# A change to a kernel

A Trainium2 kernel in raw Bass. Each change is traced through the code before it is run; then its result is given, and at the end why.

## The inputs

From the reference program:

~~~python
kernel_name = 'mk_xattn_ffn_d1_seqx_r2_80f759'
_drawn_inputs = setup_inputs
def setup_inputs(seed: int=0):
    np.random.seed(seed)
    _w = jnp.asarray
    def _rec_inputs():
        import jax
        import jax.numpy as jnp
        _rk = jax.random.key(seed)
        x = -0.000125 + 0.9999 * jax.random.normal(jax.random.fold_in(_rk, 1), (8, 100, 512), jnp.float32)
        _lenS = 100 - jax.random.randint(jax.random.fold_in(_rk, 7), (8,), 0, max(1, 100 // 4) + 1, jnp.int32)
        _lenS2 = 722 - jax.random.randint(jax.random.fold_in(_rk, 8), (8,), 0, max(1, 722 // 4) + 1, jnp.int32)
        _ctx_1024P = jax.random.normal(jax.random.fold_in(_rk, 11), (8, 16, 512), jnp.float32)
        _ctx_1024c = jax.random.dirichlet(jax.random.fold_in(_rk, 511), 0.3 * jnp.ones((16,), jnp.float32), (8, 722))
        _ctx_1024t = jnp.einsum('bsk,bkd->bsd', _ctx_1024c, _ctx_1024P)
        _ctx_1024t = _ctx_1024t * jax.lax.rsqrt(jnp.mean(jnp.square(_ctx_1024t)) + 1e-12) * 0.953939
        ctx_1024 = -1.78809e-06 + 0.0312453 * (_ctx_1024t + 0.3 * jax.random.normal(jax.random.fold_in(_rk, 611), (8, 722, 512), jnp.float32))
        return (x, ctx_1024)
    x, ctx_1024 = _rec_inputs()
    def _L0_xattn_setup():
        import jax, jax.numpy as jnp
        import numpy as np
        E, T, H, F = (16, 1024, 512, 2048)
        key = jax.random.key(seed)
        kx, k1, k2, k3 = jax.random.split(key, 4)
        s = 1.0 / np.sqrt(H)
        return {'x': jax.random.normal(kx, (E, T, H), dtype=jnp.float32), 'w1': jax.random.normal(k1, (E, F, H), dtype=jnp.float32) * s, 'v1': jax.random.normal(k2, (E, F, H), dtype=jnp.float32) * s, 'w2': jax.random.normal(k3, (E, F, H), dtype=jnp.float32) * s}
    _L0_xattn_all = _L0_xattn_setup()
    _L0_xattn_in = {k: v for k, v in _L0_xattn_all.items() if k in ()}
    del _L0_xattn_all
    def _L0_ffn_setup():
        import jax, jax.numpy as jnp
        import numpy as np
        B, S, D, F, E = (2, 1024, 512, 1024, 16)
        key = jax.random.key(seed)
        k = jax.random.split(key, 4)
        scale1 = float(np.sqrt(2.0 / D))
        scale2 = float(np.sqrt(2.0 / F))
        return {'h': jax.random.normal(k[0], (B, S, D), dtype=jnp.float32), 'router_w': jax.random.normal(k[1], (D, E), dtype=jnp.float32) * (1.0 / np.sqrt(D)), 'w1': jax.random.normal(k[2], (E, D, F), dtype=jnp.float32) * scale1, 'b1': jnp.zeros((E, F), dtype=jnp.float32), 'w2': jax.random.normal(k[3], (E, F, D), dtype=jnp.float32) * scale2, 'b2': jnp.zeros((E, D), dtype=jnp.float32)}
    _L0_ffn_all = _L0_ffn_setup()
    _L0_ffn_in = {k: v for k, v in _L0_ffn_all.items() if k in ('router_w', 'w1', 'b1', 'w2', 'b2')}
    del _L0_ffn_all
    return {'x': x, 'ctx_1024': ctx_1024, 'L0_ffn_router_w': _L0_ffn_in['router_w'], 'L0_ffn_w1': _L0_ffn_in['w1'], 'L0_ffn_b1': _L0_ffn_in['b1'], 'L0_ffn_w2': _L0_ffn_in['w2'], 'L0_ffn_b2': _L0_ffn_in['b2']}
def setup_inputs(seed=0):
    import zlib
    import numpy as np
    out = dict(_drawn_inputs(seed))
    spreads = {'L0_ffn_b1': (0.0, 0.416), 'L0_ffn_b2': (0.0, 0.407)}
    factors = {}
    for name, (base, spread) in spreads.items():
        noise = np.random.default_rng([zlib.crc32(name.encode()), seed]).standard_normal(out[name].shape)
        drawn = base * np.exp(spread * noise) if base else spread * noise
        out[name] = jnp.asarray(drawn.astype(out[name].dtype))
    for name, factor in factors.items():
        out[name] = (out[name] * factor).astype(out[name].dtype)
    return out
~~~

## The kernel

This version passes the check below. Parts that the changes do not touch are left out, as marked.

~~~python
from contextlib import ExitStack
import numpy as np
import concourse.bass as bass
from concourse import mybir
F32 = mybir.dt.float32
I32 = mybir.dt.int32
U32 = mybir.dt.uint32
ALU = mybir.AluOpType
ACT = mybir.ActivationFunctionType
AX = mybir.AxisListType
P = 128
NB, T, D, S = 8, 100, 512, 722
E, F = 16, 1024
TOK = NB * T
KD = D // P
KF = F // P
SC = -(-S // P)
CW = [min(P, S - P * c) for c in range(SC)]
XS, CS = 96, 80
SA = 3 * P
XR = 3
U = 32
Q = 4
ROW = P + 4
EARLY = 4
RING = 8
NT = TOK // U - 1
FIX = 5
EB = FIX + 1
NU = 48
MOST = E + (TOK - E) // U
KH = KF // 2
SLOTS = 5
PART = 3 * D
WL = KD * F
EPS = 1e-5
FAR = float(1 << 16)
C_ID, C_NH = 0, P
C_ONE = C_NH + 1
C_TRI = C_ONE + P
C_EM = C_TRI + T
C_HS = C_EM + E
C_OFF = C_HS + E
C_THR = C_OFF + E
C_NU = C_THR + NT + 1
C_TC = C_NU + NU
C_TW = C_TC + P
C_FAR = C_TW + NB
C_SEL = C_FAR + 1
C_ALL = C_SEL + P
def shape_constants():
    c = np.zeros((P, C_ALL), np.float32)
    p, e = np.arange(P), np.arange(E)
    c[:, C_ID:C_ID + P] = np.eye(P)
    c[:, C_NH] = -0.5
    c[:, C_ONE:C_ONE + P] = 1
    c[:, C_TRI:C_TRI + T] = p[:, None] < np.arange(T)
    c[:, C_EM:C_EM + E] = e - E
    c[:, C_OFF:C_OFF + E] = U * (e < EARLY)
    c[:, C_THR:C_THR + NT + 1] = U * np.arange(NT + 1)
    c[:, C_THR] = -1
    c[:, C_NU:C_NU + NU] = np.arange(NU)
    c[:, C_TC:C_TC + P] = p % U
    c[:, C_TW:C_TW + NB] = Q * (p[:, None] + T * np.arange(NB)) - FAR
    c[:, C_FAR] = FAR + p // U
    c[0:Q, C_SEL:C_SEL + P] = p[0:Q, None] == np.arange(P) // U
    return c
def build(nc, x, ctx_main, ctx_rest, ctxT_a, ctxT_b, router, w1, b1, w2, b2, consts, out):
    rows = nc.dram_tensor("rows", (TOK, Q * ROW), F32).ap()
    rows_q = rows.rearrange("n (j c) -> (n j) c", c=ROW)
    out_q = out.rearrange("b t (j d) -> (b t j) d", j=Q)
    with ExitStack() as stack:
        def sb(name, shape, dt=F32):
            return stack.enter_context(nc.sbuf_tensor(name, shape, dt))
        def sem(name):
            return stack.enter_context(nc.semaphore(name))
        def sems(name, n):
            return [sem(f"{name}{i}") for i in range(n)]
        W_early = sb("W_early", [P, SLOTS - 1, 2 * WL])
        area = sb("area", [P, 6 * PART])
        first_area = sb("first_area", [P, XR * D + D + KD * E])
        con = sb("con", [P, C_ALL])
        b1s, b2s = sb("b1s", [P, E, KF]), sb("b2s", [P, E, P])
        rc = sb("rc", [P, KD, E])
        xnT = sb("xnT", [P, KD, T])
        hidT = sb("hidT", [P, SC, T])
        xw = sb("xw", [T, 2, Q, ROW])
        x2T = sb("x2T", [P, KD, T])
        grow = sb("grow", [P, RING, ROW])
        res = sb("res", [P, P])
        unit = sb("unit", [P, 3 * KF * U])
        tb, rb, xT, rT = (sb(n, [P, P]) for n in ("tb", "rb", "xT", "rT"))
        tab_e, lin = sb("tab_e", [P, EARLY], U32), sb("lin", [P, NU], U32)
        idx = [sb(f"idx{i}", [P, 1], U32) for i in range(Q)]
        at = [sb(f"at{i}", [P, 1], U32) for i in range(2)]
        ends, border = sb("ends", [P, E + 1], I32), sb("border", [P, 2 * SLOTS + E + 1], I32)
        bn_x, ag_x, ve_x, rs_x = sb("bn_x", [T, 6]), sb("ag_x", [T, 2]), sb("ve_x", [T, 1]), sb("rs_x", [T, 1])
        bn_t, ag_t, ve_t = sb("bn_t", [T, 6]), sb("ag_t", [T, 2]), sb("ve_t", [T, 1])
        top, cand, who = sb("top", [T, 1]), sb("cand", [T, E]), sb("who", [T, 1])
        zt, gate, blank = (sb(n, [T, 1]) for n in ("zt", "gate", "blank"))
        hot_all, rank_tmp, rank = sb("hot_all", [T, NB, E]), sb("rank_tmp", [T, E]), sb("rank", [T, 1])
        over_tmp, quot_all, rest_all = sb("over_tmp", [T, NT]), sb("quot_all", [T, NB]), sb("rest_all", [T, NB])
        w_e, e_hot = sb("w_e", [T, EB]), sb("e_hot", [T, EB, EARLY])
        is_e, s_all, w_all, u_all = (sb(n, [T, NB]) for n in ("is_e", "s_all", "w_all", "u_all"))
        pad_now = sb("pad_now", [P, EARLY])
        n2, units, cinc, base = sb("n2", [P, E]), sb("units", [P, E]), sb("cinc", [P, E]), sb("base", [P, E])
        xin = first_area[:, 0:XR * D].rearrange("p (r d) -> p r d", r=XR)
        xn_all = first_area[:, XR * D:XR * D + D]
        xn = xn_all[0:T]
        hb0 = [unit[:, KH * U * i:KH * U * i + KH * U] for i in range(2)]
        hb = [unit[:, KH * U * (2 + i):KH * U * (3 + i)] for i in range(2)]
        hT = unit[:, 4 * KH * U:6 * KH * U].rearrange("p (c t) -> p c t", c=KF)
        tok_e = unit[0:T, 0:EB * P].rearrange("p (b q) -> p b q", b=EB)
        y = first_area[:, D:D + Q * P]
        tok_all = first_area[0:T, XR * D - NB * P + D:XR * D + D].rearrange("p (b q) -> p b q", b=NB)
        over = first_area[:, 0:E * (NT + 1)].rearrange("p (e n) -> p e n", e=E)
        rw = first_area[:, XR * D + D:XR * D + D + KD * E].rearrange("p (k e) -> p k e", k=KD)
        W = [W_early[:, s] for s in range(SLOTS - 1)] + [area[:, 0:2 * WL]]
        W1 = [w[:, 0:WL].rearrange("p (k f) -> p k f", k=KD) for w in W]
        W2 = [w[:, WL:2 * WL].rearrange("p (c d) -> p c d", c=KF) for w in W]
        def ctxT_part(n):
            at0, w = PART * (n % 3), (SA, S - SA)[n % 2]
            return area[:, at0:at0 + KD * w].rearrange("p (k s) -> p k s", k=KD)
        def ctx_part(n):
            at0 = PART * (3 + n % 3)
            return area[:, at0:at0 + PART].rearrange("p (c d) -> p c d", c=3)
        b2r = W_early[0:Q, SLOTS - 2, 0:E * P]
        plan_hid = hidT[:, :, :].rearrange("p c t -> p (c t)")
        u_hot = plan_hid[0:T, 0:NB * NU].rearrange("p (b n) -> p b n", b=NB)
        hot_base = plan_hid[0:T, NB * NU:NB * NU + NB * E].rearrange("p (b e) -> p b e", b=NB)
        ident, neg_half, ones = con[:, C_ID:C_ID + P], con[0:T, C_NH:C_NH + 1], con[:, C_ONE:C_ONE + P]
        tri, e_low = con[0:T, C_TRI:C_TRI + T], con[0:T, C_EM:C_EM + E]
        hot_sum = con[0:T, C_HS:C_HS + E]
        off, thr = con[:, C_OFF:C_OFF + E], con[:, C_THR:C_THR + NT + 1]
        u_row, t_row = con[0:T, C_NU:C_NU + NU], con[0:T, C_TC:C_TC + P]
        tok_w, far_col = con[0:T, C_TW:C_TW + NB], con[:, C_FAR:C_FAR + 1]
        spread = con[0:Q, C_SEL:C_SEL + P]
        bank = [stack.enter_context(nc.psum_tensor(f"bank{i}", [P, 512], F32)) for i in range(8)]
        p_xa, p_xb, p_att, p_t, p_two, p_lg, p_h, p_y = bank
        p_b2 = (p_y, p_h, p_two, p_att)
        p_hh, p_r = (p_h[:, 0:P], p_two[:, 0:P]), p_xb[:, 320:320 + P]
        p_lin, p_e = p_lg[:, 256:256 + NU], p_two[:, 384:384 + EARLY]
        p_rk, p_cnt, p_rc = p_lg[:, 64:64 + E], p_lg[:, 128:128 + E], p_lg[:, 192:192 + E]
        s_con0, s_con, s_bias = sem("s_con0"), sem("s_con"), sem("s_bias")
        s_x, s_T, s_C = sems("s_x_in", XR), sems("s_T", 3), sems("s_C", 3)
        s_b2r, s_b2ps, s_b2, s_r = sem("s_b2r"), sem("s_b2ps"), sem("s_b2"), sem("s_r")
        s_w = [sems(f"s_w{i}_", 4) for i in range(SLOTS)]
        s_row, s_er = sems("s_row", 2), sems("s_er", EARLY)
        s_g, s_done = sems("s_g", RING), sems("s_done", 2)
        s_xnps, s_xps, s_x2ps, s_lgps, s_rkps = sem("s_xnps"), sems("s_xps", 2), sem("s_x2ps"), sem("s_lgps"), sem("s_rkps")
        s_att0, s_att, s_rcps, s_cnt = sem("s_att0"), sem("s_att"), sem("s_rcps"), sem("s_cnt")
# ... lines 152 to 160 left out
        s_plan, s_ends, s_blank = sem("s_plan"), sem("s_ends"), sem("s_blank")
        s_tab_e, s_lin = sem("s_tab_e"), sem("s_lin")
        s_tb0, s_tb, s_xT, s_res = sem("s_tb0"), sem("s_tb"), sem("s_xT"), sem("s_res")
        s_h, s_hc, s_hb, s_act = sems("s_h", 2), sems("s_hc", 2), sems("s_hb", 2), sems("s_act", 2)
        s_y, s_yo, s_yfree, s_idx, s_at, s_rows = (sem(n) for n in ("s_y", "s_yo", "s_yfree", "s_idx", "s_at", "s_rows"))
        s_apart_p = sem("s_apart_p")
        block = stack.enter_context(nc.Block())
        def t_count(n):
            return 16 * (n // 3 + 1)
        def c_count(n):
            return sum(48 if m % 2 else 16 for m in range(n % 3, n + 1, 3))
        def rows_landed(eng, b):
            eng.wait_ge(s_row[0], 16 * (b // 2 + 1))
            if b > 0:
                eng.wait_ge(s_row[1], 16 * ((b + 1) // 2))
        def end_of(eng, e):
            return eng.value_load(ends[0:1, e:e + 1], min_val=e + 1, max_val=MOST - (E - 1 - e))
        def border_at(eng, n):
            return eng.value_load(border[0:1, bass.ds(n, 1)], min_val=1, max_val=MOST + EARLY + 1)
        @block.sync
        def _(sp):
            def load_x(b):
                sp.dma_start(xin[0:XS, b % XR, :], x[b][0:XS]).then_inc(s_x[b % XR], 16)
                if b == 0:
                    return
                load_x_rest(b)
            def load_x_rest(b):
                sp.dma_start(xin[XS:T, b % XR, :], x[b][XS:T]).then_inc(s_x[b % XR], 16)
            def load_ctxT(n):
                sp.dma_start(ctxT_part(n), (ctxT_a, ctxT_b)[n % 2][n // 2]).then_inc(s_T[n % 3], 16)
            def load_ctx(n):
                if n % 2 == 0:
                    sp.dma_start(ctx_part(n), ctx_main[n // 2][:, 0:3, :]).then_inc(s_C[n % 3], 16)
                else:
                    rest = ctx_rest[n // 2]
                    sp.dma_start(ctx_part(n)[:, 0:2, :], ctx_main[n // 2][:, 3:5, :]).then_inc(s_C[n % 3], 16)
                    sp.dma_start(ctx_part(n)[0:CS, 2, :], rest[0:CS]).then_inc(s_C[n % 3], 16)
                    sp.dma_start(ctx_part(n)[CS:CW[-1], 2, :], rest[CS:CW[-1]]).then_inc(s_C[n % 3], 16)
            def load_w(e, piece):
                w, src = (W1, w1) if piece < 2 else (W2, w2)
                n = (KD, KF)[piece // 2] // 2
                h = piece % 2
                sp.dma_start(w[e % SLOTS][:, n * h:n * h + n], src[e][:, n * h:n * h + n]
                             ).then_inc(s_w[e % SLOTS][piece], 16)
# ... lines 205 to 253 left out
            for e in range(SLOTS, E):
                end = end_of(sp, e - SLOTS)
                sp.wait_ge(s_h[1], sp.snap(end + EARLY))
                load_w(e, 0)
                load_w(e, 1)
                sp.wait_ge(s_y, sp.snap(end + (EARLY + 1)))
                load_w(e, 2)
                load_w(e, 3)
        @block.tensor
        def _(pe):
            def transpose_xn(b):
                pe.wait_ge(s_xn, b + 1)
                for k in range(KD):
                    last = nc.tensor.transpose(p_t[:, T * k:T * k + T], xn[:, P * k:P * k + P], ident[0:T, 0:T])
                last.then_inc(s_xnps, 1)
            def hidden(b, c):
                n = 2 * b + c // 3
                if c % 3 == 0:
                    pe.wait_ge(s_T[n % 3], t_count(n))
                bank_c = (p_xa, p_xb)[c // 3]
                at0 = T * (c % 3)
                for k in range(KD):
                    last = nc.tensor.matmul(bank_c[0:CW[c], at0:at0 + T],
                                            ctxT_part(n)[:, k, P * (c % 3):P * (c % 3) + CW[c]], xnT[:, k, :],
                                            start=(k == 0), stop=(k == KD - 1))
                if c % 3 == 2:
                    last.then_inc(s_xps[c // 3], 1)
            def attention(b, c):
                n = 2 * b + c // 3
                if c % 3 == 0:
                    pe.wait_ge(s_C[n % 3], c_count(n))
                    pe.wait_ge(s_hid[c // 3], b + 1)
                last = nc.tensor.matmul(p_att[0:T, :], hidT[0:CW[c], c, :], ctx_part(n)[0:CW[c], c % 3, :],
                                        start=(c == 0), stop=(c == SC - 1))
                if c == 2:
                    last.then_inc(s_att0, 1)
                if c == SC - 1:
                    last.then_inc(s_att, 1)
            def transpose_x2(b):
                pe.wait_ge(s_x2, b + 1)
                for j in range(Q):
                    last = nc.tensor.transpose(p_t[:, T * j:T * j + T], xw[:, b % 2, j, 0:P], ident[0:T, 0:T])
                last.then_inc(s_x2ps, 1)
            def logits(b):
                pe.wait_ge(s_x2T, b + 1)
                for k in range(KD):
                    last = nc.tensor.matmul(p_lg[0:T, 0:E], x2T[:, k, :], rc[:, k, :],
                                            start=(k == 0), stop=(k == KD - 1))
                last.then_inc(s_lgps, 1)
            def ranks(b):
                pe.wait_ge(s_hot, b + 1)
                pe.wait_ge(s_sum, b + (b > FIX))
                nc.tensor.matmul(p_rk[0:T, :], tri, hot_all[:, b, :], start=True, stop=False)
                nc.tensor.matmul(p_rk[0:T, :], ones[0:T, 0:T], hot_sum, start=False, stop=True).then_inc(s_rkps, 1)
            def early_slots():
                pe.wait_ge(s_eslot, 1)
                for b in range(EB):
                    last = nc.tensor.matmul(p_e, tok_e[:, b, :], e_hot[:, b, :], start=(b == 0), stop=(b == EB - 1))
                last.then_inc(s_eps, 1)
            def all_slots():
                pe.wait_ge(s_tok, NB)
                pe.wait_ge(s_u, 1)
                for b in range(NB):
                    last = nc.tensor.matmul(p_lin, tok_all[:, b, :], u_hot[:, b, :], start=(b == 0), stop=(b == NB - 1))
                last.then_inc(s_linps, 1)
            def counts(summed):
                pe.wait_ge(s_sum, summed)
                nc.tensor.matmul(p_cnt, ones[0:T, :], hot_sum, start=True, stop=True).then_inc(s_cnt, 1)
            def last_counts():
                pe.wait_ge(s_hot, NB)
                pe.wait_ge(s_sum, NB)
                nc.tensor.matmul(p_cnt, ones[0:T, :], hot_sum, start=True, stop=False)
                nc.tensor.matmul(p_cnt, ones[0:T, :], hot_all[:, NB - 1, :], start=False, stop=True).then_inc(s_cnt, 1)
            def weights_of(e):
                if isinstance(e, int):
                    return e % SLOTS, 16 * (e // SLOTS) + 16
                slot, turn = e
                return slot, turn
            def first_layer(v, e, half):
                slot, landed = weights_of(e)
                if half == 0:
                    pe.wait_ge(s_xT, v)
                for k in range(KD):
                    if half == 0 and k % 2 == 0:
                        pe.wait_ge(s_w[slot][k // 2], landed)
                    w = W1[slot][:, k, :].rearrange("p (c q l) -> p q c l", c=KF, q=Q)
                    for q in range(Q):
# ... lines 341 to 344 left out
            def residual(v):
                pe.wait_ge(s_res, v)
                for q in range(Q):
                    last = nc.tensor.matmul(p_r[U * q:U * q + U, :], rT[:, U * q:U * q + U], ident,
                                            start=True, stop=True, tile_position=(0, U * q))
                last.then_inc(s_r, 1)
            def second_layer(v, e):
                second_half(v, e, 0)
                second_half(v, e, 1)
            def second_half(v, e, half):
                slot, landed = weights_of(e)
                if half == 0:
                    pe.wait_ge(s_yo, v)
                for c in range(KH * half, KH * half + KH):
                    if c % KH == 0:
                        pe.wait_ge(s_act[c // KH], v)
                        pe.wait_ge(s_w[slot][2 + c // KH], landed)
                    for q in range(Q):
                        last = nc.tensor.matmul(p_y[U * q:U * q + U, 0:P], hT[:, c, :],
# ... lines 364 to 368 left out
            for i in range(Q):
                nc.tensor.matmul(p_b2[i][:, :], spread, b2r[:, 512 * i:512 * i + 512], start=True, stop=True).then_inc(s_b2ps, 1)
            pe.wait_ge(s_con0, 16)
            transpose_xn(0)
            for b in range(NB):
                pe.wait_ge(s_xnT, b + 1)
                if b == 0:
                    pe.wait_ge(s_zero, 1)
                else:
                    pe.wait_ge(s_hid[0], b)
                hidden(b, 0)
# ... lines 380 to 385 left out
                if b > 0:
                    logits(b - 1)
                    pe.wait_ge(s_hid[1], b)
                else:
                    pe.wait_ge(s_con, 16 + 16 * KD)
                    for k in range(KD):
# ... lines 392 to 398 left out
                if b > 0:
                    pe.wait_ge(s_x2, b)
                else:
                    pe.wait_ge(s_b2, Q)
                for c in range(3):
# ... lines 404 to 415 left out
            def unit_of(e, v):
                first_layer(v, e, 0)
                first_layer(v, e, 1)
                residual(v)
                second_layer(v, e)
            def body(first, k):
                begin = border_at(pe, pe.snap(first + k))
                end = border_at(pe, pe.snap(first + (k + 1)))
                turn = pe.snap((first // SLOTS * 4 + SLOTS) // SLOTS * 16)
                with pe.Fori(begin, end) as v:
                    unit_of((k, turn), v)
            with pe.Fori(0, SLOTS + E, SLOTS) as first:
                body(first, 0)
                with pe.If(first < E):
                    pe.wait_ge(s_ends, 1)
                    body(first, 1)
                    with pe.If(first < 1):
                        all_slots()
                    body(first, 2)
                    body(first, 3)
                    with pe.If(first > 0):
                        body(first, SLOTS - 1)
        @block.scalar
        def _(act):
            def copy_rows(dst, src, wait, signal, b):
                act.wait_ge(wait, b + 1)
                nc.scalar.copy(dst[:, :, :], src[:, 0:KD * T].rearrange("p (k t) -> p k t", k=KD)).then_inc(signal, 1)
            def gelu_part(b, part):
                act.wait_ge(s_xps[part], b + 1)
                if b > 0:
                    act.wait_ge(s_att, b)
                nc.scalar.activation(hidT[:, 3 * part:3 * part + 3, :],
                                     (p_xa, p_xb)[part][:, 0:3 * T].rearrange("p (c t) -> p c t", c=3),
                                     ACT.Gelu_apprx_tanh).then_inc(s_gelu[part], 1)
            def gate_tanh(b):
                act.wait_ge(s_z, b + 1)
                nc.scalar.activation(gate[:, :], zt[:, :], ACT.Tanh, scale=0.5).then_inc(s_tanh, 1)
            def gelu_unit(v, half):
                act.wait_ge(s_hb[half], v)
                nc.scalar.activation(hT[:, KH * half:KH * half + KH, :],
                                     hb[half].rearrange("p (c t) -> p c t", c=KH), ACT.Gelu).then_inc(s_act[half], 1)
# ... lines 457 to 475 left out
            gelu_unit(1, 1)
            for j in range(1, EARLY):
                gelu_unit(j + 1, 0)
                gelu_unit(j + 1, 1)
            act.wait_ge(s_ends, 1)
            past = act.value_load(border[0:1, SLOTS + E:SLOTS + E + 1], min_val=E + EARLY + 1, max_val=MOST + EARLY + 1)
            with act.Fori(EARLY + 1, past) as v:
                gelu_unit(v, 0)
                gelu_unit(v, 1)
        @block.vector
        def _(dve):
            def x_stats(b):
                src = xin[0:T, b % XR, :]
                dve.wait_ge(s_x[b % XR], 32 * (b // XR) + 32)
                nc.vector.bn_stats(bn_x[:, :], src).then_inc(s_bnx, 1)
                dve.wait_ge(s_bnx, b + 1)
                nc.vector.bn_aggr(ag_x[:, :], bn_x[:, :]).then_inc(s_agx, 1)
                dve.wait_ge(s_agx, b + 1)
                nc.vector.tensor_scalar(ve_x[:, :], ag_x[:, 1:2], EPS, None, ALU.add).then_inc(s_vex, 1)
            def x_norm(b):
                dve.wait_ge(s_rsx, b + 1)
                if b > 0:
                    dve.wait_ge(s_xnps, b)
                nc.vector.tensor_scalar(xn, xin[0:T, b % XR, :], ag_x[:, 0:1], rs_x[:, 0:1], ALU.subtract, ALU.mult
                                        ).then_inc(s_xn, 1)
            def add_x2(b):
                dve.wait_ge(s_att, b + 1)
                if b > 1:
                    dve.wait_ge(s_row[b % 2], 16 * (b // 2))
                nc.vector.tensor_tensor(xw[:, b % 2, :, 0:P].rearrange("p g (k r) -> p g k r", k=KD),
                                        xin[0:T, b % XR, :].rearrange("p (k g r) -> p g k r", k=KD, g=Q),
                                        p_att[0:T, :].rearrange("p (k g r) -> p g k r", k=KD, g=Q), ALU.add
                                        ).then_inc(s_x2, 1)
            def x2_stats(b):
                dve.wait_ge(s_x2, b + 1)
                nc.vector.bn_stats(bn_t[:, :], xw[:, b % 2, :, 0:P]).then_inc(s_bnt, 1)
                dve.wait_ge(s_bnt, b + 1)
                nc.vector.bn_aggr(ag_t[:, :], bn_t[:, :]).then_inc(s_agt, 1)
                dve.wait_ge(s_agt, b + 1)
                nc.vector.tensor_scalar(ve_t[:, :], ag_t[:, 1:2], EPS, None, ALU.add).then_inc(s_vet, 1)
                nc.vector.tensor_copy(xw[:, b % 2, :, P + 1:P + 2], ag_t[:, 0:1].unsqueeze(1).to_broadcast([T, Q, 1]))
            def multiply(b, part):
                dve.wait_ge(s_gelu[part], b + 1)
                here = hidT[:, 3 * part:3 * part + 3, :]
                nc.vector.tensor_tensor(here, here, (p_xa, p_xb)[part][:, 0:3 * T].rearrange("p (c t) -> p c t", c=3),
                                        ALU.mult).then_inc(s_hid[part], 1)
            def route(b):
                dve.wait_ge(s_lgps, b + 1)
                nc.vector.tensor_reduce(top[:, :], p_lg[0:T, 0:E], AX.X, ALU.max).then_inc(s_top, 1)
                dve.wait_ge(s_top, b + 1)
                nc.vector.scalar_tensor_tensor(out=cand[:, :], in0=p_lg[0:T, 0:E], scalar=top[:, 0:1], in1=e_low,
                                               op0=ALU.is_ge, op1=ALU.mult).then_inc(s_cand, 1)
                dve.wait_ge(s_cand, b + 1)
                nc.vector.tensor_reduce(who[:, :], cand[:, :], AX.X, ALU.min).then_inc(s_who, 1)
                dve.wait_ge(s_who, b + 1)
                nc.vector.tensor_scalar(hot_all[:, b, :], e_low, who[:, 0:1], None, ALU.is_equal).then_inc(s_hot, 1)
                dve.wait_ge(s_rst, b + 1)
                nc.vector.tensor_tensor(zt[:, :], top[:, :], xw[:, b % 2, 0, P + 2:P + 3], ALU.mult).then_inc(s_z, 1)
            def place_rows(b):
                dve.wait_ge(s_rkps, b + 1)
                nc.vector.tensor_tensor_reduce(rank_tmp[:, :], p_rk[0:T, :], hot_all[:, b, :], 1.0, 0.0,
                                               ALU.mult, ALU.add, rank[:, :]).then_inc(s_rank, 1)
                if b + 1 < NB:
                    nc.vector.tensor_tensor(hot_sum, hot_sum, hot_all[:, b, :], ALU.add).then_inc(s_sum, 1)
                dve.wait_ge(s_rank, b + 1)
                nc.vector.tensor_scalar(over_tmp[:, :], thr[0:T, 1:NT + 1], rank[:, 0:1], None, ALU.is_le
                                        ).then_inc(s_over, 1)
                dve.wait_ge(s_over, b + 1)
                nc.vector.tensor_reduce(quot_all[:, b:b + 1], over_tmp[:, :], AX.X, ALU.add).then_inc(s_quot, 1)
                dve.wait_ge(s_quot, b + 1)
                nc.vector.tensor_scalar(rest_all[:, b:b + 1], quot_all[:, b:b + 1], -float(U), rank[:, 0:1],
                                        ALU.mult, ALU.add).then_inc(s_rest, 1)
            def write_gate(b):
                dve.wait_ge(s_tanh, b + 1)
                nc.vector.tensor_scalar(xw[:, b % 2, :, P + 3:P + 4], gate[:, 0:1].unsqueeze(1).to_broadcast([T, Q, 1]),
                                        0.5, 0.5, ALU.mult, ALU.add).then_inc(s_gate, 1)
            def fix_early():
                dve.wait_ge(s_cnt, 1)
                nc.vector.tensor_scalar(pad_now[:, :], p_cnt[:, 0:EARLY], float(U), -1.0, ALU.min, ALU.mult
                                        ).then_inc(s_plan, 1)
                dve.wait_ge(s_plan, 1)
                nc.vector.scalar_tensor_tensor(out=hot_sum[0:1, 0:EARLY], in0=pad_now[0:1, :], scalar=float(U),
                                               in1=hot_sum[0:1, 0:EARLY], op0=ALU.add, op1=ALU.add).then_inc(s_sum, 1)
            def early_tokens():
                dve.wait_ge(s_rest, EB)
                nc.vector.scalar_tensor_tensor(out=w_e[:, :], in0=quot_all[:, 0:EB], scalar=0.0, in1=tok_w[:, 0:EB],
                                               op0=ALU.is_equal, op1=ALU.mult).then_inc(s_we, 1)
                nc.vector.tensor_tensor(tok_e, t_row.unsqueeze(1).to_broadcast([T, EB, P]),
                                        rest_all[:, 0:EB].unsqueeze(2).to_broadcast([T, EB, P]), ALU.is_equal)
                dve.wait_ge(s_we, 1)
                nc.vector.tensor_tensor(e_hot[:, :, :], hot_all[:, 0:EB, 0:EARLY],
                                        w_e[:, :].unsqueeze(2).to_broadcast([T, EB, EARLY]), ALU.mult
                                        ).then_inc(s_eslot, 1)
            def early_table():
                dve.wait_ge(s_eps, 1)
                nc.vector.tensor_scalar(tab_e[:, :], p_e, far_col, None, ALU.add).then_inc(s_tab_e, 1)
            def plan_ends():
                dve.wait_ge(s_cnt, 2)
                nc.vector.tensor_tensor(n2[:, :], p_cnt, off, ALU.subtract).then_inc(s_plan, 1)
                dve.wait_ge(s_plan, 2)
                nc.vector.tensor_tensor(over, n2[:, :].unsqueeze(2).to_broadcast([P, E, NT + 1]),
                                        thr.unsqueeze(1).to_broadcast([P, E, NT + 1]), ALU.is_gt).then_inc(s_plan, 1)
                dve.wait_ge(s_plan, 3)
                nc.vector.tensor_reduce(units[:, :], over, AX.X, ALU.add).then_inc(s_plan, 1)
                dve.wait_ge(s_plan, 4)
                nc.vector.tensor_tensor_scan(cinc[:, :], ones[:, 0:E], units[:, :], 0.0, ALU.mult, ALU.add
                                             ).then_inc(s_plan, 1)
                dve.wait_ge(s_plan, 5)
                nc.vector.tensor_scalar(border[:, SLOTS + 1:SLOTS + 1 + E], cinc[:, :], float(EARLY + 1), None, ALU.add
                                        ).then_inc(s_ends, 1)
                nc.vector.tensor_copy(ends[:, 0:E], cinc[:, :]).then_inc(s_ends, 1)
                nc.vector.tensor_scalar(ends[:, E:E + 1], cinc[:, E - 1:E], -float(RING), None, ALU.add).then_inc(s_ends, 1)
                nc.vector.tensor_tensor(base[:, :], cinc[:, :], units[:, :], ALU.subtract).then_inc(s_plan, 1)
            def token_weights(b0, n, done):
                to = slice(b0, b0 + n)
                dve.wait_ge(s_rest, b0 + n)
                nc.vector.tensor_reduce(is_e[:, to], hot_all[:, to, 0:EARLY], AX.X, ALU.add).then_inc(s_weight, 1)
                dve.wait_ge(s_weight, done + 1)
                nc.vector.tensor_tensor(s_all[:, to], quot_all[:, to], is_e[:, to], ALU.subtract).then_inc(s_weight, 1)
                dve.wait_ge(s_weight, done + 2)
                nc.vector.scalar_tensor_tensor(out=w_all[:, to], in0=s_all[:, to], scalar=0.0, in1=tok_w[:, to],
                                               op0=ALU.is_ge, op1=ALU.mult).then_inc(s_weight, 1)
                dve.wait_ge(s_weight, done + 3)
                for b in range(b0, b0 + n):
                    nc.vector.tensor_scalar(tok_all[:, b, :], t_row, rest_all[:, b:b + 1], w_all[:, b:b + 1],
                                            ALU.is_equal, ALU.mult).then_inc(s_tok, 1)
            def plan_units():
                dve.wait_ge(s_plan, 6)
                nc.vector.tensor_tensor(hot_base, hot_all[:, :, :], base[0:T, :].unsqueeze(1).to_broadcast([T, NB, E]),
                                        ALU.mult).then_inc(s_plan, 1)
                dve.wait_ge(s_plan, 7)
                nc.vector.tensor_reduce(u_all[:, :], hot_base, AX.X, ALU.add).then_inc(s_plan, 1)
                dve.wait_ge(s_plan, 8)
                nc.vector.tensor_tensor(u_all[:, :], u_all[:, :], s_all[:, :], ALU.add).then_inc(s_plan, 1)
                dve.wait_ge(s_plan, 9)
                nc.vector.tensor_tensor(u_hot, u_row.unsqueeze(1).to_broadcast([T, NB, NU]),
                                        u_all[:, :].unsqueeze(2).to_broadcast([T, NB, NU]), ALU.is_equal
                                        ).then_inc(s_u, 1)
            def unit_table():
                dve.wait_ge(s_linps, 1)
                nc.vector.tensor_scalar(lin[:, :], p_lin, far_col, None, ALU.add).then_inc(s_lin, 1)
            def of(x):
                return x if isinstance(x, int) else dve.snap(x)
            def row_of(j):
                at0 = of(j % RING) * ROW
                flat = grow[:, :, :].rearrange("p r c -> p (r c)")
                return lambda lo, n: flat[:, bass.ds(at0 + lo, n)]
            def fetch(j, signal):
                row = row_of(j)
                nc.vector.tensor_scalar(tb[:, :], row(0, P), row(P + 1, 1), row(P + 2, 1), ALU.subtract, ALU.mult)
                nc.vector.tensor_copy(rb[:, :], row(0, P)).then_inc(signal, 1)
            def turn_tokens(signal, v):
                dve.wait_ge(signal, v)
                nc.vector.transpose(xT[:, :], tb[:, :]).then_inc(s_xT, 1)
            def b1_of(e):
                if isinstance(e, int):
                    return b1s[:, e, :]
                return b1s[:, :, :].rearrange("p e c -> p (e c)")[:, bass.ds(dve.snap(e * KF), KF)]
            def b2_of(e):
                if isinstance(e, int):
                    return b2s[:, e, :]
                return b2s[:, :, :].rearrange("p e c -> p (e c)")[:, bass.ds(dve.snap(e * P), P)]
            def hidden(v, e, half):
                dve.wait_ge(s_h[half], v)
                nc.vector.transpose(hb0[half], p_hh[half]).then_inc(s_hc[half], 1)
                dve.wait_ge(s_hc[half], v)
                nc.vector.tensor_tensor(hb[half].rearrange("p (n t) -> p n t", n=KH),
                                        hb0[half].rearrange("p (n t) -> p n t", n=KH),
                                        b1_of(e).rearrange("p (n h) -> p h n", h=2)[:, half, :].unsqueeze(2
                                                           ).to_broadcast([P, KH, U]), ALU.add).then_inc(s_hb[half], 1)
            def residual(j, v, e):
                dve.wait_ge(s_r, v)
                nc.vector.transpose(rT[:, :], rb[:, :])
                nc.vector.scalar_tensor_tensor(out=res[:, :], in0=b2_of(e), scalar=row_of(j)(P + 3, 1), in1=p_r,
                                               op0=ALU.mult, op1=ALU.add).then_inc(s_res, 1)
            def finish(j, v):
                dve.wait_ge(s_y, v)
                dve.wait_ge(s_yfree, v)
                dve.wait_ge(s_res, v)
                to = of(j % Q) * P
                nc.vector.scalar_tensor_tensor(out=y[:, bass.ds(to, P)], in0=p_y[:, 0:P], scalar=row_of(j)(P + 3, 1),
                                               in1=res[:, :], op0=ALU.mult, op1=ALU.add).then_inc(s_yo, 1)
            dve.sem_inc(s_yo, 1)
            dve.sem_inc(s_y, 1)
            nc.vector.memset(p_xb[U * 2:P, 2 * T:3 * T], 0.0).then_inc(s_zero, 1)
            nc.vector.memset(xw[:, :, :, P:P + 1], 0.0)
            nc.vector.memset(blank[:, :], 0.0)
            for n in range(SLOTS + 1):
                nc.vector.memset(border[:, n:n + 1], min(n, EARLY) + 1)
            nc.vector.memset(first_area[3 * U:P, 0:XR * D + D], 0.0).then_inc(s_zero, 1)
            dve.wait_ge(s_zero, 2)
# ... lines 667 to 669 left out
            nc.vector.scalar_tensor_tensor(out=rc[:, :, :], in0=p_rc.unsqueeze(1).to_broadcast([P, KD, E]),
                                           scalar=-1.0 / D, in1=rw, op0=ALU.mult, op1=ALU.add).then_inc(s_rc, 1)
            dve.wait_ge(s_con, 16 + 16 * KD)
            for b in range(NB):
# ... lines 674 to 731 left out
            turn_tokens(s_tb, 3)
            residual(2, 3, 2)
            finish(2, 4)
            hidden(4, 3, 0)
            hidden(4, 3, 1)
            dve.wait_ge(s_g[0], 16)
            fetch(4, s_tb)
            turn_tokens(s_tb, 4)
            residual(3, 4, 3)
            dve.wait_ge(s_ends, 1)
            with dve.Fori(0, E) as e:
                begin = border_at(dve, dve.snap(e + SLOTS))
                end = border_at(dve, dve.snap(e + (SLOTS + 1)))
                with dve.Fori(begin, end) as v:
                    finish(v + (RING - 2), v)
                    hidden(v, e, 0)
                    hidden(v, e, 1)
                    dve.wait_ge(s_rows, v)
                    fetch(v, s_tb)
                    turn_tokens(s_tb, v)
                    residual(v + (RING - 1), v, e)
            past = border_at(dve, SLOTS + E)
            finish(past + (RING - 2), past)
        @block.gpsimd
        def _(pool):
            def inverse_root(b, ve, dst, n, s_ve, s_rs):
                pool.wait_ge(s_ve, b + 1)
                nc.gpsimd.tensor_tensor(dst, ve[:, 0:1].to_broadcast([T, n]), neg_half.to_broadcast([T, n]), ALU.pow
                                        ).then_inc(s_rs, 1)
            def put_rows(b):
                pool.wait_ge(s_gate, b + 1)
                nc.gpsimd.dma_start(rows[T * b:T * b + T, :], xw[:, b % 2, :, :].rearrange("p j c -> p (j c)")
                                    ).then_inc(s_row[b % 2], 16)
            def number(x):
                return x if isinstance(x, int) else pool.snap(x)
            def put_out(j, r, index):
                nc.gpsimd.indirect_dma_start(out_q, bass.IndirectOffsetOnAxis(ap=index, axis=0),
                                             y[:, P * r:P * r + P], None,
                                             bounds_check=bound_piece, oob_is_err=False).then_inc(s_done[r % 2], 16)
                if not isinstance(j, int) or j > 0:
                    pool.wait_ge(s_done[1 - r % 2], number(8 * j + 8 * (r % 2)))
                pool.sem_inc(s_yfree, 1)
            def gather(r, index):
                nc.gpsimd.indirect_dma_start(grow[:, (r + EARLY) % RING, :], None, rows_q,
                                             bass.IndirectOffsetOnAxis(ap=index, axis=0),
                                             bounds_check=bound_piece, oob_is_err=False).then_inc(s_g[r], 16)
            def landed(i, r):
                pool.wait_ge(s_g[r], number(2 * i + (16 - 2 * r)))
                pool.sem_inc(s_rows, 1)
            def step(i, r, ahead=True):
                nc.gpsimd.tensor_copy(at[r % 2][:, :], lin[:, bass.ds(i, 1)]).then_inc(s_at, 1)
                if ahead:
                    nc.gpsimd.tensor_copy(idx[r % Q][:, :], lin[:, bass.ds(pool.snap(i + RING), 1)]).then_inc(s_idx, 1)
                pool.wait_ge(s_at, pool.snap(i + 1))
                pool.wait_ge(s_yo, pool.snap(i + (EARLY + 2)))
                pool.sem_inc(s_apart_p, 1)
                put_out(i + EARLY, r % Q, at[r % 2][:, :])
                if ahead:
                    pool.wait_ge(s_idx, pool.snap(i + 1))
                    pool.sem_inc(s_apart_p, 1)
                    gather(r, idx[r % Q][:, :])
            pool.sem_inc(s_yfree, 4)
            pool.sem_inc(s_rows, 3)
            bound_early, bound_piece = pool.to_reg(Q * T * (NB - 1) - 1), pool.to_reg(Q * TOK - 1)
            nc.gpsimd.memset(grow[:, :, :], 0.0).then_inc(s_blank, 1)
            pool.wait_ge(s_con0, 16)
            inverse_root(0, ve_x, rs_x[:, :], 1, s_vex, s_rsx)
            for b in range(NB):
                if b > 0:
                    inverse_root(b - 1, ve_t, xw[:, (b - 1) % 2, :, P + 2], Q, s_vet, s_rst)
                if b + 1 < NB:
                    inverse_root(b + 1, ve_x, rs_x[:, :], 1, s_vex, s_rsx)
                if b == FIX + 2:
                    rows_landed(pool, FIX)
                    pool.wait_ge(s_tab_e, 1)
                    pool.wait_ge(s_blank, 1)
                    for e in range(EARLY):
                        nc.gpsimd.indirect_dma_start(grow[:, e, :], None, rows_q[0:Q * T * EB],
                                                     bass.IndirectOffsetOnAxis(ap=tab_e[:, e:e + 1], axis=0),
                                                     bounds_check=bound_early, oob_is_err=False).then_inc(s_er[e], 16)
                if b > 0:
                    put_rows(b - 1)
            inverse_root(NB - 1, ve_t, xw[:, (NB - 1) % 2, :, P + 2], Q, s_vet, s_rst)
            put_rows(NB - 1)
            pool.wait_ge(s_yo, 2)
            put_out(0, 0, tab_e[:, 0:1])
            pool.wait_ge(s_yo, 3)
            put_out(1, 1, tab_e[:, 1:2])
            rows_landed(pool, NB - 1)
            pool.wait_ge(s_lin, 1)
            for i in range(Q):
                gather(i, lin[:, i:i + 1])
            pool.wait_ge(s_yo, EARLY)
            put_out(2, 2, tab_e[:, 2:3])
            for i in range(2):
                landed(i, i)
                gather(Q + i, lin[:, Q + i:Q + i + 1])
            pool.wait_ge(s_yo, EARLY + 1)
            put_out(3, 3, tab_e[:, 3:4])
            for i in range(2, EARLY):
                landed(i, i)
                gather(Q + i, lin[:, Q + i:Q + i + 1])
            landed(Q, Q)
            pool.wait_ge(s_ends, 3)
            ahead = pool.value_load(ends[0:1, E:E + 1], min_val=E - RING, max_val=MOST - RING)
            left = pool.snap(ahead % RING)
            whole = pool.snap(ahead // RING * RING)
            def tail(n):
                for r in range(n):
                    step(whole + r, r)
                    landed(whole + (r + RING - 3), (r + RING - 3) % RING)
                for r in range(n, n + RING):
                    step(whole + r, r % RING, False)
                    if r + RING - 3 < n + RING:
                        landed(whole + (r + RING - 3), (r + RING - 3) % RING)
                    else:
                        pool.sem_inc(s_rows, 1)
            with pool.Fori(0, whole, RING) as i:
                for r in range(RING):
                    step(i + r, r)
                    landed(i + (r + RING - 3), (r + RING - 3) % RING)
            for n in range(RING):
                with pool.If(left == n):
                    tail(n)
            for r in range(2):
                done = pool.snap(ahead + (1 - r))
                pool.wait_ge(s_done[r], pool.snap(done // 2 * 16 + 8 * (RING + EARLY)))
            for r in range(RING):
                landings = pool.snap(ahead + (2 * RING - 1 - r))
                pool.wait_ge(s_g[r], pool.snap(landings // RING * 16))
            pool.sem_inc(s_apart_p, 1)
def kernel(x, ctx_1024, L0_ffn_router_w, L0_ffn_w1, L0_ffn_b1, L0_ffn_w2, L0_ffn_b2):
    import concourse.bacc as bacc
    from concourse.bass_utils import run_bass_kernel_spmd
    def laid(a, shape, order):
        return np.ascontiguousarray(np.transpose(np.reshape(np.asarray(a), shape), order))
    ctx = np.asarray(ctx_1024)
    full = P * (SC - 1)
    arrays = {
        "x": np.ascontiguousarray(x),
        "ctx_main": laid(ctx[:, 0:full], (NB, SC - 1, P, D), (0, 2, 1, 3)),
        "ctx_rest": np.ascontiguousarray(ctx[:, full:S]),
        "ctxT_a": laid(ctx[:, 0:SA], (NB, SA, KD, P), (0, 3, 2, 1)),
        "ctxT_b": laid(ctx[:, SA:S], (NB, S - SA, KD, P), (0, 3, 2, 1)),
        "router": laid(L0_ffn_router_w, (KD, P, E), (1, 0, 2)),
        "w1": laid(L0_ffn_w1, (E, KD, P, F), (0, 2, 1, 3)),
        "b1": laid(L0_ffn_b1, (E, 2, 4, P), (3, 0, 2, 1)).reshape(P, E, KF),
        "w2": laid(L0_ffn_w2, (E, KF, P, D), (0, 2, 1, 3)),
        "b2": np.ascontiguousarray(L0_ffn_b2),
        "consts": shape_constants(),
    }
    nc = bacc.Bacc("TRN2", target_bir_lowering=False, num_devices=1)
    args = [nc.dram_tensor(f"in_{n}", a.shape, mybir.dt.from_np(a.dtype), kind="ExternalInput").ap()
            for n, a in arrays.items()]
    out = nc.dram_tensor("out", (NB, T, D), F32, kind="ExternalOutput").ap()
    build(nc, *args, out)
    r = run_bass_kernel_spmd(nc, [{f"in_{n}": a for n, a in arrays.items()}], core_ids=[0])
    return r.results[0]["out"]
~~~

## The check

Each version is built for the chip and then run in the instruction-level simulator with its race detector on. The run must end, and the outputs must be finite and agree with the reference within bounds. A version can fail by a data race, a semaphore race, a deadlock, NaN or inf, wrong values, a read of memory that it has not written, or a refusal by the build. The simulator fills memory that was never written with NaN and refuses most reads of bytes that still belong to an earlier tile.

## Change 1, to the kernel above

~~~diff
--- before.py
+++ after.py
@@ -90,7 +90,7 @@
         res = sb("res", [P, P])
         unit = sb("unit", [P, 3 * KF * U])
         tb, rb, xT, rT = (sb(n, [P, P]) for n in ("tb", "rb", "xT", "rT"))
-        tab_e, lin = sb("tab_e", [P, EARLY], U32), sb("lin", [P, NU], U32)
+        tab_e, lin = sb("tab_e", [P, EARLY], U32), sb("lin", [P, NU + RING], U32)
         idx = [sb(f"idx{i}", [P, 1], U32) for i in range(Q)]
         at = [sb(f"at{i}", [P, 1], U32) for i in range(2)]
         ends, border = sb("ends", [P, E + 1], I32), sb("border", [P, 2 * SLOTS + E + 1], I32)
@@ -613,7 +613,7 @@
                                         ).then_inc(s_u, 1)
             def unit_table():
                 dve.wait_ge(s_linps, 1)
-                nc.vector.tensor_scalar(lin[:, :], p_lin, far_col, None, ALU.add).then_inc(s_lin, 1)
+                nc.vector.tensor_scalar(lin[:, 0:NU], p_lin, far_col, None, ALU.add).then_inc(s_lin, 1)
             def of(x):
                 return x if isinstance(x, int) else dve.snap(x)
             def row_of(j):
@@ -778,18 +778,19 @@
             def landed(i, r):
                 pool.wait_ge(s_g[r], number(2 * i + (16 - 2 * r)))
                 pool.sem_inc(s_rows, 1)
-            def step(i, r, ahead=True):
+            def step(i, r, ahead, behind):
                 nc.gpsimd.tensor_copy(at[r % 2][:, :], lin[:, bass.ds(i, 1)]).then_inc(s_at, 1)
-                if ahead:
-                    nc.gpsimd.tensor_copy(idx[r % Q][:, :], lin[:, bass.ds(pool.snap(i + RING), 1)]).then_inc(s_idx, 1)
+                nc.gpsimd.tensor_copy(idx[r % Q][:, :], lin[:, bass.ds(pool.snap(i + RING), 1)]).then_inc(s_idx, 1)
                 pool.wait_ge(s_at, pool.snap(i + 1))
                 pool.wait_ge(s_yo, pool.snap(i + (EARLY + 2)))
                 pool.sem_inc(s_apart_p, 1)
                 put_out(i + EARLY, r % Q, at[r % 2][:, :])
-                if ahead:
-                    pool.wait_ge(s_idx, pool.snap(i + 1))
-                    pool.sem_inc(s_apart_p, 1)
+                pool.wait_ge(s_idx, pool.snap(i + 1))
+                pool.sem_inc(s_apart_p, 1)
+                with pool.If(i < ahead):
                     gather(r, idx[r % Q][:, :])
+                with pool.If(i < behind):
+                    landed(i + (RING - 3), (r + RING - 3) % RING)
             pool.sem_inc(s_yfree, 4)
             pool.sem_inc(s_rows, 3)
             bound_early, bound_piece = pool.to_reg(Q * T * (NB - 1) - 1), pool.to_reg(Q * TOK - 1)
@@ -834,25 +835,19 @@
             landed(Q, Q)
             pool.wait_ge(s_ends, 3)
             ahead = pool.value_load(ends[0:1, E:E + 1], min_val=E - RING, max_val=MOST - RING)
-            left = pool.snap(ahead % RING)
-            whole = pool.snap(ahead // RING * RING)
-            def tail(n):
-                for r in range(n):
-                    step(whole + r, r)
-                    landed(whole + (r + RING - 3), (r + RING - 3) % RING)
-                for r in range(n, n + RING):
-                    step(whole + r, r % RING, False)
-                    if r + RING - 3 < n + RING:
-                        landed(whole + (r + RING - 3), (r + RING - 3) % RING)
-                    else:
-                        pool.sem_inc(s_rows, 1)
+            total = pool.snap(ahead + RING)
+            behind = pool.snap(ahead + 3)
+            whole = pool.snap(total // RING * RING)
+            left = pool.snap(total % RING)
+            def rest(r):
+                with pool.If(left > r):
+                    step(pool.snap(whole + r), r, ahead, behind)
+                    if r + 2 < RING:
+                        rest(r + 1)
             with pool.Fori(0, whole, RING) as i:
                 for r in range(RING):
-                    step(i + r, r)
-                    landed(i + (r + RING - 3), (r + RING - 3) % RING)
-            for n in range(RING):
-                with pool.If(left == n):
-                    tail(n)
+                    step(pool.snap(i + r), r, ahead, behind)
+            rest(0)
             for r in range(2):
                 done = pool.snap(ahead + (1 - r))
                 pool.wait_ge(s_done[r], pool.snap(done // 2 * 16 + 8 * (RING + EARLY)))
~~~

### Trace

1. The diff, hunk by hunk.
 - `lin` grows from [P, 48] to [P, 56] U32, 32 bytes per partition.
 - `unit_table` writes `lin[:, 0:NU]` instead of `lin[:, :]`.
 - `step` loses its Python flag. The `idx` copy and the `s_idx` wait now run in every step; the gather sits under `pool.If(i < ahead)`, and a `landed(i + 5, ...)` under `pool.If(i < behind)`.
 - The tail: `left`/`whole` were taken from `ahead` and are now taken from `total = ahead + RING`. `tail(n)` with its eight unrolled `If` bodies goes, and with it the line `pool.sem_inc(s_rows, 1)` in its `else` branch. A nested `rest(r)` replaces it. The loop calls `step` alone, `landed` having moved inside.

2. Number of steps. `ends[E]` is written as `cinc[:, E - 1:E]` plus `-float(RING)`, so with N units after the early ones, `ahead` = N − 8 and `total` = N. MOST = 16 + 784//32 = 40, so N lies in 16 to 40. Old: whole loop plus `tail` gave (ahead//8)*8 + ahead%8 + 8 = N steps. New: loop N//8*8, then `rest` runs r = 0 up to left − 1. For N = 21, whole = 16 and left = 5: `If(5 > 0)` through `If(5 > 4)` run, `If(5 > 5)` does not. That makes 21 steps, i = 0..20. For left = 7, r = 6 is the last, and `6 + 2 < 8` is false, so nothing further is emitted. The step count is right.

3. Are unwritten columns of `lin` read? The `idx` copy reads column i + 8 in every step now; the largest i is N − 1 = 39, so column 47. `unit_table` writes 0..47 and `pool.wait_ge(s_lin, 1)` comes before the first use. Columns 48..55 only satisfy static bounds: whole ≤ 40 plus 6 plus 8 is 54, below 56. The operands `lin[:, 0:NU]` and `p_lin` are both [P, 48]. No NaN is read here.

4. Is the `idx` slot reuse ordered? Step i overwrites `idx[i % 4]`, last used by the gather of step i − 4, which fetches lin number i + 4. That gather is present when i − 4 < N − 8, i.e. i < N − 4. Step i − 1 runs `landed(i + 4)` when i − 1 < `behind` = N − 5, which is the same condition. So each existing gather has been waited for before its index is overwritten. In the final four steps the copy is made with no live reader. `s_idx` counts i + 1 in each step, matching its now unconditional increment.

5. `at` slot reuse: step i writes `at[i % 2]`, used by `put_out` of step i − 2. In step i − 1 `put_out` waits on `s_done[1 - r % 2]`, the parity of that earlier DMA. The lines are unaltered and still run once per step, so this closes too.

6. Landing order in the steps: `landed(13, 5)` at i = 8, r = 0 waits `s_g[5]` for 2*13 + 16 − 10 = 32, two gathers into that slot: lin 5 before the loop, lin 13 in step 5. Step 5 ran the gather if 5 < N − 8. `landed(13)` runs only if 8 < N − 5, i.e. N > 13, the same condition. No wait on an absent gather.

7. Now the removed increment. Question: does anything need the `s_rows` counts that `tail` supplied through `else: pool.sem_inc(s_rows, 1)`?
 The reader is vector: `dve.wait_ge(s_rows, v)` followed by `fetch(v, s_tb)`, in the loop from `border_at(dve, e + SLOTS)` to `border_at(dve, e + SLOTS + 1)`.
 Begin at e = 0: `border[5]` = min(5, 4) + 1 = 5. End at e = 15: `border[21]` = cinc[15] + 5 = N + 5. So v runs 5..N + 4, and the wait is unconditional in each trip. The last asks for `s_rows` ≥ N + 4.

8. Count the increments of `s_rows` in the new version.
 - Start: `pool.sem_inc(s_rows, 3)` gives 3.
 - Before the loop: `landed` for i = 0, 1, then 2, 3, then `landed(Q, Q)`, five more: 8.
 - In the steps: one for each i < `behind` = N − 5, so N − 5 more: N + 3.
 For N = 21: 3 + 5 + 16 = 24, and the last vector trip, v = 25, asks for 25. The previous version added 5 through the `else` branch (steps N − 5..N − 1), reaching N + 8 = 29.
 Check of the scheme: `landed(k)` brings the count to k + 4, and `fetch(v)` takes lin number v − 4, so trip v wants exactly `landed(v − 4)`. The last trip, v = N + 4, prefetches lin number N, which does not exist. Its data are of no use, but its wait is real, and only the removed increments met it. No other printed line increments `s_rows`.

9. Could the vector engine pass regardless, or could the pool engine supply the count later? In trip v = N + 4 the vector first runs `finish(v + 6, v)`, bringing `s_yo` to N + 4 (1 from `sem_inc`, three printed or implied finishes up to `finish(2, 4)` giving 4, then one per v). Then come `hidden` and the wait for `s_rows` ≥ N + 4.
 Pool: step i waits `s_yo` ≥ i + 6. Step N − 2 needs N + 4, which is met. Step N − 1 needs N + 5, which only `finish(past + (RING - 2), past)` gives, after the vector loop. The vector is held inside the loop, so pool stays in step N − 1. That step would not increment `s_rows` even if it went on, since N − 1 < N − 5 is false, and the final `pool.sem_inc` is on `s_apart_p`.
 Vector waits for `s_rows`, pool waits for `s_yo`. TensorE, in unit N + 4, also lacks the `s_res` value from the `residual` after the blocked wait's turn only if it needs it; the two-engine stall does not depend on that.
 The Trainium skill's page on debugging hangs names an unsatisfiable set of semaphore waits as a usual cause of a kernel hang.

10. Does this depend on the data? N cancels: N + 3 against N + 4 for every N from 16 to 40. Every schedule reaches it.

11. Remaining places. The final waits `s_done` and `s_g` use `ahead` as before, and the gather count is still 8 + ahead. `s_yfree` gains one per `put_out`, unchanged in number. The nested `If` blocks sit on the pool engine alone; conditions compare registers. Growth of 32 bytes in SBUF is small. Omitted vector lines precede the loop.

12. Weighing. The new reads of `lin`, `idx` and `at` are ordered. The missing trailing `s_rows` increment leaves the vector engine one count short in its last trip on every schedule, with pool then waiting for `s_yo` for ever. The forecast is a hang after almost all units have been computed, without an earlier race or wrong read found.

Verdict before the run: it deadlocks (chance of passing: 4 in 100).

### Result

The version deadlocked.

~~~text
DeadlockException: Deadlock detected!
simulate(): machine quiescent with 5 timeline(s) still parked — deadlock:
  Core 0: PL waits for DVE, DVE waits for PL.
  The program has branches, so an instruction said to be still to come may never run.
  Core 0: PL is stuck at I-2952 (EventSemaphore, just before kernel.py:768): s_yo (Sem217) is 32 and must be >= 33. DVE I-2228 (TensorScalarPtr, kernel.py:656) adds 1 on each pass of its loop, and DVE is stuck in that loop at I-3238; 1 more instruction would add to it.
  Core 0: DVE is stuck at I-3238 (FusedRegOps, just before kernel.py:625): s_rows (Sem221) is 31 and must be >= 32. PL I-2974 (EventSemaphore) would add 1, but comes 10 instructions after I-2952, where PL is stuck; 3 more instructions would add to it.
  Core 0: SP is stuck at I-3193 (EventSemaphore, just after kernel.py:203): barrier_Pool_Activation_PE_DVE_SP_release (Sem97) is 0 and must be >= 1. PL I-3196 (EventSemaphore) would add 4, but comes 77 instructions after I-2952, where PL is stuck.
  Core 0: PE is stuck at I-3189 (EventSemaphore): barrier_Pool_Activation_PE_DVE_SP_release (Sem97) is 0 and must be >= 1. PL I-3196 (EventSemaphore) would add 4, but comes 77 instructions after I-2952, where PL is stuck.
  Core 0: ACT is stuck at I-3187 (EventSemaphore): barrier_Pool_Activation_PE_DVE_SP_release (Sem97) is 0 and must be >= 1. PL I-3196 (EventSemaphore) would add 4, but comes 77 instructions after I-2952, where PL is stuck.
~~~

## Trying a fix

Step 8 found this, and step 9 the circle. With N = 28, `s_rows` stops at N + 3 = 31 while vector wants 32; pool, in step N − 1 = 27, wants `s_yo` at 33 and sees 32. The increment must run in every step, the landing wait only below `behind`.

~~~diff
--- before.py
+++ after.py
@@ -791,5 +791,7 @@
                     gather(r, idx[r % Q][:, :])
                 with pool.If(i < behind):
-                    landed(i + (RING - 3), (r + RING - 3) % RING)
+                    pool.wait_ge(s_g[(r + RING - 3) % RING],
+                                 number(2 * (i + (RING - 3)) + (16 - 2 * ((r + RING - 3) % RING))))
+                pool.sem_inc(s_rows, 1)
             pool.sem_inc(s_yfree, 4)
             pool.sem_inc(s_rows, 3)
~~~

Step N − 5 now raises `s_rows` to N + 4, before step N − 1 blocks on `s_yo`, and the total returns to N + 8 as in the passing kernel. Where a gather exists, its `s_g` wait still precedes the increment. The last fetch reads an old slot that no gather is writing. The remaining risk is a fault in the last step or final waits that the deadlock hid; those counts agree with the passing kernel. Chance of passing: 91 in 100.

The patched version passed the check.

The run confirms that with one `s_rows` increment per step, the kernel ends and passes; the patched version was not run on a chip. The patch cures the fault and keeps the conditional gathers and the nested tail. The cause's "must run in every step" is too strong: vector's last trip lacked one count, and any one of steps N − 5 to N − 2 could supply it. The other four satisfy no wait.

## Why change 1 failed

The rule, a wait above all its increments never ends, follows from the code's arithmetic and the message. Before the change, the `else` branch of `tail` protected vector's last trip: its `pool.sem_inc(s_rows, 1)` ran in the last five steps, though no data stood behind it. The Trainium skill's page on debugging hangs lists unsatisfiable waits as a hang cause, so a chip would hang too (not run).

The trace in hindsight. The forecast of a hang was right; steps 8 and 9 decided it, and the patched version, which restores the count, passed.

Step 9 has one false clause: "TensorE, in unit N + 4, also lacks the `s_res` value". The message shows PE at the closing barrier I-3189, so it had passed that unit. The cycle does not use the clause.

Step 9's "three printed or implied finishes" and step 11's remark on omitted vector lines rested on left-out code; the printed semaphore values bear out the counts.

To carry over. When an unrolled tail is folded into a conditional step, recount every semaphore increment the removed branches gave, including those with no data behind them, against the consumer's last wait.
